# A change to a kernel

A Trainium2 kernel in raw Bass. Each change is traced through the code before it is run; then its result is given, and at the end why.

## The inputs

The reference program's inputs, by name, type and shape:

~~~text
L0_attn_x: float32 [8, 512, 256]
L0_attn_in_proj_w: float32 [256, 1024]
L0_attn_conv_w: float32 [512, 1, 4]
L0_attn_conv_b: float32 [512]
L0_attn_x_proj_w: float32 [512, 160]
L0_attn_dt_proj_w: float32 [128, 512]
L0_attn_dt_proj_b: float32 [512]
L0_attn_out_proj_w: float32 [512, 256]
L0_attn_A_log: float32 [512, 16]
L0_attn_D_param: float32 [512]
L0_ffn_ln1_w: float32 [256]
L0_ffn_ln2_w: float32 [256]
L0_ffn_Wq: float32 [256, 256]
L0_ffn_Wk: float32 [256, 256]
L0_ffn_Wv: float32 [256, 256]
L0_ffn_Wo: float32 [256, 256]
L0_ffn_A: float32 [256, 16]
L0_ffn_B: float32 [16, 1024]
L0_ffn_W_in_base: float32 [1024, 256]
L0_ffn_W_up_base: float32 [1024, 256]
L0_ffn_W_down: float32 [256, 1024]
L1_attn_Wq: float32 [256, 128]
L1_attn_Wk: float32 [256, 128]
L1_attn_Wv: float32 [256, 256]
L1_attn_Wgk1: float32 [256, 16]
L1_attn_Wgk2: float32 [16, 128]
L1_attn_bgk2: float32 [128]
L1_attn_Wg: float32 [256, 256]
L1_attn_g_norm_weight: float32 [64]
L1_attn_Wo: float32 [256, 256]
L1_ffn_router_w: float32 [32, 256]
L1_ffn_gate_w: float32 [32, 96, 256]
L1_ffn_up_w: float32 [32, 96, 256]
L1_ffn_down_w: float32 [32, 256, 96]
~~~

## The kernel

This version passes the check below. Parts that the changes do not touch are left out, as marked.

~~~python
from contextlib import ExitStack
import numpy as np
import concourse.bass as bass
from concourse import mybir
F32 = mybir.dt.float32
BF16 = mybir.dt.bfloat16
ALU = mybir.AluOpType
ACT = mybir.ActivationFunctionType
AX = mybir.AxisListType
P = 128
BATCH, SEQ, HID = 8, 512, 256
NT = SEQ // P
NF = HID // P
INTER, NSTATE, DTRANK, KCONV = 512, 16, 128, 4
NCT = INTER // P
NSSM = DTRANK + 2 * NSTATE
HEADS, HD, RANK, FFN = 16, 16, 16, 1024
HPT = 4
NQT = HEADS // HPT
GH, GK, GV, CHUNK = 4, 32, 64, 64
NCHUNK = SEQ // CHUNK
GHK, GHV = GH * GK, GH * GV
EXPERTS, EI, TOPK = 32, 96, 4
NFT = FFN // P
NMT = EXPERTS * EI // P
# ... lines 26 to 35 stand in the diff
    return AT["units"] + (AT["out"] - 6 - AT["units"]) * unit / (NSTATE // 2 * NCT)
def weave(rest, scan):
    start = next(scan)
# ... lines 39 to 57 left out
class Signal:
    def __init__(self, sem, per, primed=False):
        self.sem, self.per, self.primed = sem, per, primed
    def at(self, turn, k):
        return (turn + 1) * self.per + k if self.primed else turn * self.per + k
class Steps(Signal):
    def __init__(self, sem, name, counted):
        super().__init__(sem, counted.get(name, 1))
        self.n, self.name, self.counted = 0, name, counted
    def step(self, instruction):
        self.n += 1
        return self.n
    def named(self, turn, name):
        return self.at(turn, self.counted.get(name, 1))
# ... lines 72 to 90 stand in the diff
        return self.freed[self.jobs[self.index[key]][1]].sem
    def freed_at(self, turn, key):
# ... lines 93 to 118 stand in the diff
    jobs += [("nT", c, "act") for c in range(NF)]
    jobs += [("low", 0, "act"), ("gk", 0, "act"), ("gq", 0, "act"), ("gkey", 0, "act")]
    jobs += [("gv", i, "dve") for i in range(2)] + [("gg", i, "act") for i in range(2)]
    jobs += [("kdT", 0, "act")]
    jobs += [("dS", c, "dve") for c in range(NCHUNK - 1)] + [("AT", t, "dve") for t in range(NT)]
    jobs += [("GO", t, "act") for t in range(NT)] + [("goT", c, "act") for c in range(NF)]
    jobs += [("gout", i, "dve") for i in range(2)]
# ... lines 126 to 138 stand in the diff
        def sb(name, floats, dt=F32, parts=P):
            used[0] += floats * (2 if dt == BF16 else 4)
            return ctx.enter_context(nc.sbuf_tensor(name, [parts, floats], dt))
        def sem(name):
            return ctx.enter_context(nc.semaphore(name))
# ... lines 144 to 168 left out
        gk2 = sb("gk2", GHK, parts=RANK)
        gnorm = sb("gnorm", GV)
        wo_a = sb("wo_a", NF * RANK)[:, :].rearrange("p (c r) -> p c r", c=NF)
# ... lines 172 to 177 stand in the diff
        expert_starts = sb("expert_starts", NT * EXPERTS)
        select = sb("select", NMT * P, BF16, parts=3 * EXPERTS)
        minus_half = sb("minus_half", 16)
# ... lines 181 to 198 left out
        ssm = decay_all[:, 0:NT * NSSM].rearrange("p (t n) -> p t n", t=NT)
# ... lines 200 to 213 left out
        NSLOT = 3
        wslot = sb("wslot", NSLOT * WT)[:, :].rearrange("p (s n) -> p s n", s=NSLOT)
        R = sb("rest", 20 * SEQ)
        def area(first, n, count=1):
# ... lines 218 to 227 stand in the diff
        oT = xT
        act_gate = area(0, SEQ, 2).rearrange("p (s t) -> p s t", s=2)
        inner = area(2, SEQ, 2).rearrange("p (s t) -> p s t", s=2)
# ... lines 231 to 249 left out
        NE = NT * EXPERTS
        rt = {n: area(4, SEQ, 4)[:, i * NE:(i + 1) * NE] for i, n in
              enumerate(("e", "gt", "eq", "pre", "sel", "lm"))}
# ... lines 253 to 262 stand in the diff
        d_free = Signal(sem("d_free"), NT + 2, primed=True)
        weights_in = sem("weights_in")
# ... lines 265 to 267 left out
        x_in = Signal(sem("x_in"), 16)
        xa_free = Signal(sem("xa_free"), 1, primed=True)
        bc_out = Signal(sem("bc_out"), 16)
        bc_in = [Signal(sem(f"bc_in{i}"), 16 * NSTATE // 4) for i in range(2)]
        pair_used = Signal(sem("pair_used"), NSTATE // 2, primed=True)
        NU = NSTATE // 2 * NCT
        decay_ready = Signal(sem("decay_ready"), NU)
        decay_used = Signal(sem("decay_used"), NU)
        unit_done = Signal(sem("unit_done"), NU)
        unit_added = Signal(sem("unit_added"), NU)
# ... lines 278 to 285 stand in the diff
        sa = Steps(sem("scan_act_steps"), "scan_a", counted)
        rv = Steps(sem("rest_dve_steps"), "rest_v", counted)
        rp = Steps(sem("rest_pool_steps"), "rest_p", counted)
        ra = Steps(sem("rest_act_steps"), "rest_a", counted)
        mark = {}
        bc_dram = nc.dram_tensor("bc_dram", [2 * NSTATE, SEQ], F32).ap()
        def marked(name, k):
            mark[name] = k
            return k
        passed = sem("passed")
        def apart(eng):
            eng.sem_inc(passed, 1)
        block = ctx.enter_context(nc.Block())
        @block.sync
        def _(sp):
            sp.sem_inc(out_stored.sem, out_stored.per)
# ... lines 302 to 307 left out
            def scan_in(turn):
# ... lines 309 to 315 left out
                for pair in range(NSTATE // 2):
                    yield unit_at(NCT * (pair - 1)) + 4 if pair > 1 else AT["dtn"] + 3
                    sp.wait_ge(pair_used.sem, pair_used.at(turn, pair - 1))
                    rows = bc_dram.rearrange("(g n) t -> g n t", g=2)[:, 2 * pair:2 * pair + 2, :]
# ... lines 320 to 336 left out
        def _(pool):
            g = nc.gpsimd
            k = [0]
            def const(ins):
                k[0] += 1
                ins.then_inc(const_steps, 1)
                pool.wait_ge(const_steps, k[0])
            const(g.memset(ident[:, :], 0.0))
            const(g.affine_select(out=ident[:, :], in_=ident[:, :], compare_op=ALU.not_equal, fill=1.0,
                                  base=0, pattern=[[-1, P]], channel_multiplier=1))
            const(g.tensor_copy(ident_b[:, :], ident[:, :]))
# ... lines 348 to 353 stand in the diff
                const(g.affine_select(out=part, in_=part, compare_op=ALU.is_ge, fill=0.0, base=0,
                                      pattern=[[0, GH], [1, CHUNK]], channel_multiplier=-1))
            const(g.memset(blockdiag[:, :], 0.0))
# ... lines 357 to 361 left out
            const(g.memset(expert_starts[:, 0:NE:EXPERTS], 0.0))
            const(g.memset(select[:, :], 0.0))
            for part in range(3):
# ... lines 365 to 370 stand in the diff
                s = steps.step(g.tensor_scalar(out_, in_, scale, eps, ALU.mult, ALU.add).then_inc(steps.sem, 1))
                pool.wait_ge(steps.sem, steps.at(turn, s))
                return steps.step(g.tensor_tensor(out_, out_, minus_half[:, 0:n], ALU.pow).then_inc(steps.sem, 1))
            def scan_part(turn):
# ... lines 375 to 381 left out
                s = sp_.step(g.tensor_scalar(a_ss[:, 0:NT], a_ss[:, 0:NT], 1.0 / DTRANK, 1e-6, ALU.mult, ALU.add).then_inc(sp_.sem, 1))
                s = sp_.step(g.tensor_scalar(a_ss[:, NT:3 * NT], a_ss[:, NT:3 * NT], 1.0 / NSTATE, 1e-6, ALU.mult, ALU.add).then_inc(sp_.sem, 1))
# ... lines 384 to 401 left out
                for unit in range(NU):
                    yield unit_at(unit) + 4
                    c, slot = unit % NCT, unit % 2
                    pool.wait_ge(unit_done.sem, unit_done.at(turn, unit + 1))
                    if unit < NCT:
                        g.tensor_tensor(yacc[:, c], drive[:, slot, 0], drive[:, slot, 1], ALU.add).then_inc(unit_added.sem, 1)
                    else:
                        s = sp_.step(g.tensor_tensor(drive[:, slot, 0], drive[:, slot, 0], drive[:, slot, 1], ALU.add).then_inc(sp_.sem, 1))
                        pool.wait_ge(sp_.sem, sp_.at(turn, s))
                        g.tensor_tensor(yacc[:, c], yacc[:, c], drive[:, slot, 0], ALU.add).then_inc(unit_added.sem, 1)
            def rest_part(turn):
# ... lines 413 to 417 left out
                pool.wait_ge(rp.sem, rp.at(turn, s))
                s = rp.step(g.tensor_tensor(rs2[:, :], rs[:, :], rs[:, :], ALU.mult).then_inc(rp.sem, 1))
                pool.wait_ge(rp.sem, rp.at(turn, s))
                s = rp.step(g.tensor_tensor(rs2[:, :], rs2[:, :], mv[:, :, 1], ALU.mult).then_inc(rp.sem, 1))
                pool.wait_ge(rp.sem, rp.at(turn, s))
                apart(pool)
                marked("rs2", power(rp, turn, rs2[:, :], rs2[:, :], 1.0, 1e-6, NT))
                yield MLP_END - 2
                pool.wait_ge(rv.sem, rv.named(turn, "mv1"))
                apart(pool)
                marked("rs1", power(rp, turn, rs[:, :], mv[:, :, 1], 1.0, 1e-5, NT))
                pool.wait_ge(rv.sem, rv.named(turn, "att_done"))
                apart(pool)
                marked("qbd0", rp.step(g.memset(R[:, 11 * SEQ:15 * SEQ], 0.0).then_inc(rp.sem, 1)))
# ... lines 432 to 434 left out
                s = rp.step(g.tensor_scalar(cs, g_abs, 1.0, -1.0, ALU.add, ALU.add).then_inc(rp.sem, 1))
                pool.wait_ge(ra.sem, ra.named(turn, "g_log"))
                pool.wait_ge(rp.sem, rp.at(turn, s))
                s = rp.step(g.tensor_tensor(cs, g_log, cs, ALU.subtract).then_inc(rp.sem, 1))
                pool.wait_ge(rp.sem, rp.at(turn, s))
                s = rp.step(g.tensor_tensor(cs, cs, g_abs, ALU.add).then_inc(rp.sem, 1))
                pool.wait_ge(rp.sem, rp.at(turn, s))
                marked("g_soft", rp.step(g.tensor_tensor(g_log, cs, g_relu, ALU.add).then_inc(rp.sem, 1)))
# ... lines 443 to 445 left out
                for h in range(GH):
                    rows = slice(h * GK, (h + 1) * GK)
                    s = rp.step(g.tensor_copy(qbd[rows, :, h, :], gq[rows, :].rearrange("p (c i) -> p c i", c=NCHUNK)).then_inc(rp.sem, 1))
                    pool.wait_ge(rp.sem, rp.at(turn, s))
                    apart(pool)
                marked("qbd", s)
                pool.wait_ge(B.freed_sem(("gg", 1)), B.freed_at(turn, ("gg", 1)))
                for t in range(NT):
                    s = rp.step(g.tensor_tensor(gg[:, t].rearrange("p (h n) -> p h n", h=GH), gg[:, t].rearrange("p (h n) -> p h n", h=GH), gnorm[:, :].unsqueeze(1).broadcast_to([P, GH, GV]), ALU.mult).then_inc(rp.sem, 1))
# ... lines 455 to 457 left out
                apart(pool)
                marked("g_rr", power(rp, turn, g_ss[:, :], g_ss[:, :], 1.0 / GV, 1e-5, NT * GH))
                yield GLA + 26
# ... lines 461 to 466 stand in the diff
            with pool.Fori(0, BATCH - 1) as turn:
                weave(rest_part(turn), scan_part(turn + 1))
            for _ in rest_part(BATCH - 1):
                pass
        @block.scalar
        def _(act):
            a = nc.scalar
            act.sem_inc(A.freed["act"].sem, A.freed["act"].per)
            act.sem_inc(B.freed["act"].sem, B.freed["act"].per)
            act.wait_ge(weights_in, 80)
            a.activation(a_neg, a_neg, ACT.Exp).then_inc(prep, 1)
            act.wait_ge(prep, 1)
            a.activation(a_neg, a_neg, ACT.Copy, scale=-1.0).then_inc(prep, 1)
            a.activation(g_nbias[:, :], g_bias, ACT.Copy, scale=-1.0).then_inc(prep, 1)
            act.wait_ge(prep, 3)
            def empty(ring, turn, key, dst, func=ACT.Copy, src=None, **kw):
                act.wait_ge(ring.ready.sem, ring.filled_at(turn, key))
                b = ring.bank(key)
                a.activation(dst, b[:, :] if src is None else src(b), func, **kw).then_inc(ring.freed_sem(key), 1)
            def scan_part(turn):
# ... lines 487 to 501 left out
                for i in range(2):
                    act.wait_ge(A.ready.sem, A.filled_at(turn, ("ssm", i)))
                    b = A.bank(("ssm", i))
                    src = b[:, :].rearrange("p (t n) -> p t n", t=2)[:, :, 0:NSSM]
                    s = sa.step(a.activation(ssm_sq[:, 2 * i:2 * i + 2], src, ACT.Square).then_inc(sa.sem, 1))
                    a.activation(ssm[:, 2 * i:2 * i + 2], src, ACT.Copy).then_inc(A.freed_sem(("ssm", i)), 1)
# ... lines 508 to 521 left out
                for c in range(NCT):
                    act.wait_ge(sa.sem, sa.at(turn, mark[f"sp_exp{c}"]))
                    marked(f"sp_log{c}", sa.step(a.activation(sp_log[:, c], sp_exp[:, c], ACT.Ln, bias=1.0).then_inc(sa.sem, 1)))
                act.wait_ge(sp_.sem, sp_.named(turn, "decay_zero"))
                for unit in range(NU):
                    yield unit_at(unit) - 3
                    pair, c, slot = unit // NCT, unit % NCT, unit % 2
# ... lines 529 to 534 left out
            def rest_part(turn):
                ra.n = 0
                for c in range(NF):
                    act.wait_ge(B.ready.sem, B.filled_at(turn, ("zT", c)))
                    b = B.bank(("zT", c))
                    a.activation(xT[:, c], b[:, :], ACT.Identity, scale=ln1[:, c:c + 1])
                    a.activation(hT[:, c], b[:, :], ACT.Identity, scale=ln2[:, c:c + 1]).then_inc(B.freed_sem(("zT", c)), 1)
# ... lines 542 to 563 stand in the diff
                yield MLP
                for f in range(NFT):
                    act.wait_ge(inner_ready.sem, inner_ready.at(turn, f - 1))
                    act.wait_ge(B.ready.sem, B.filled_at(turn, ("gate", f)))
# ... lines 568 to 575 left out
                act.wait_ge(B.ready.sem, B.filled_at(turn, ("gk", 0)))
                b = B.bank(("gk", 0))
                s = ra.step(a.activation(g_abs, b[:, :], ACT.Abs, bias=g_bias).then_inc(ra.sem, 1))
                a.activation(g_relu, b[:, :], ACT.Relu, bias=g_nbias[:, :], scale=-1.0).then_inc(B.freed_sem(("gk", 0)), 1)
                act.wait_ge(ra.sem, ra.at(turn, s))
                s = marked("g_exp", ra.step(a.activation(g_abs, g_abs, ACT.Exp, scale=-1.0).then_inc(ra.sem, 1)))
# ... lines 582 to 585 left out
                for i in range(2):
                    empty(B, turn, ("gg", i), gg[:, 2 * i:2 * i + 2], ACT.Silu,
                          src=lambda b: b[:, :].rearrange("p (t n) -> p t n", t=2))
# ... lines 589 to 599 left out
                    act.wait_ge(B.ready.sem, B.filled_at(turn, ("GO", t)))
                    b = B.bank(("GO", t))
                    s = ra.step(a.activation(go_sq[:, t], b[:, 0:GHV], ACT.Square).then_inc(ra.sem, 1))
                    a.activation(go[:, t], b[:, 0:GHV], ACT.Copy).then_inc(B.freed_sem(("GO", t)), 1)
# ... lines 604 to 629 left out
        def _(dve):
# ... lines 631 to 637 left out
            def bc2(ap, n):
                return ap.unsqueeze(2).broadcast_to([P, ap.shape[1], n])
# ... lines 640 to 652 left out
            def scan_part(turn):
# ... lines 654 to 675 left out
                dve.wait_ge(A.freed_sem(("ssm", 1)), A.freed_at(turn, ("ssm", 1)))
# ... lines 677 to 687 left out
                for unit in range(NU):
                    yield unit_at(unit)
                    pair, c, slot = unit // NCT, unit % NCT, unit % 2
# ... lines 691 to 716 left out
                for i in range(2):
# ... lines 718 to 720 left out
                    ins = d.tensor_tensor(xa[:, t], xa[:, t], b[:, :].rearrange("p (t n) -> p t n", t=2), ALU.add)
# ... lines 722 to 730 left out
            def rest_part(turn):
                rv.n = 0
                dve.wait_ge(A.freed_sem(("out", 1)), A.freed_at(turn, ("out", 1)))
                s = norm_stats(rv, turn, xa, stats, mv, "mv0")
                dve.wait_ge(rp.sem, rp.named(turn, "rs0"))
# ... lines 736 to 738 left out
                s = rv.step(d.tensor_tensor(xb, xa, nrm, ALU.add).then_inc(rv.sem, 1))
                dve.wait_ge(rv.sem, rv.at(turn, s))
                dve.sem_inc(xa_free.sem, 1)
                dve.wait_ge(rp.sem, rp.named(turn, "rs2"))
                for t in range(NT):
                    s = rv.step(d.tensor_scalar(nrm[:, t], nrm[:, t], rs2[:, t:t + 1], None, ALU.mult).then_inc(rv.sem, 1))
                marked("zn", s)
                yield 2
# ... lines 747 to 787 stand in the diff
                b = B.bank(("hA", 0))
                dve.wait_ge(B.freed_sem(("mod", 0)), B.freed_at(turn, ("mod", 0)))
                ins = d.scalar_tensor_tensor(gmod, tanhT, 0.1, b[0:RANK, :], ALU.mult, ALU.mult)
                ins.then_inc(B.freed_sem(("hA", 0)), 1)
                yield MLP
                for f in range(NFT):
                    dve.wait_ge(B.ready.sem, B.filled_at(turn, ("up", f)))
                    b = B.bank(("up", f))
                    dve.wait_ge(B.freed_sem(("gate", f)), B.freed_at(turn, ("gate", f)))
                    dve.wait_ge(down_done.sem, down_done.at(turn, f - 1))
                    s = rv.step(d.tensor_tensor(inner[:, f % 2], act_gate[:, f % 2], b[:, :], ALU.mult).then_inc(rv.sem, 1))
                    dve.wait_ge(rv.sem, rv.at(turn, s))
                    dve.sem_inc(B.freed["dve"].sem, 1)
                    dve.sem_inc(inner_ready.sem, 1)
# ... lines 802 to 812 left out
                last = cs[:, CHUNK - 1:SEQ:CHUNK]
# ... lines 814 to 829 left out
                for c in range(NCHUNK - 1):
                    dve.wait_ge(B.ready.sem, B.filled_at(turn, ("dS", c)))
                    b = B.bank(("dS", c))
                    ins = d.tensor_tensor(state[:, c + 1], b[:, 0:GHV], blockdiag[:, :], ALU.mult)
# ... lines 834 to 840 left out
                    dve.wait_ge(B.ready.sem, B.filled_at(turn, ("AT", t)))
                    b = B.bank(("AT", t))
                    d.tensor_tensor(at_m[:, t], b[:, 0:GH * CHUNK], tri[:, :], ALU.mult).then_inc(B.freed_sem(("AT", t)), 1)
# ... lines 844 to 850 left out
                    dve.wait_ge(B.freed_sem(("GO", t)), B.freed_at(turn, ("GO", t)))
# ... lines 852 to 866 left out
                dve.wait_ge(B.ready.sem, B.filled_at(turn, ("rt", 0)))
# ... lines 868 to 873 left out
                ins = d.tensor_tensor(by(rt["lm"]), by(b[:, 0:NE]), bc2(top, EXPERTS), ALU.subtract)
                ins.then_inc(B.freed_sem(("rt", 0)), 1)
                dve.wait_ge(B.freed_sem(("rt", 0)), B.freed_at(turn, ("rt", 0)))
# ... lines 877 to 914 left out
                for f in range(NFT, NWT):
# ... lines 916 to 918 left out
                    ins = d.tensor_tensor(act_gate[:, f % 2], act_gate[:, f % 2], b[:, :], ALU.mult)
# ... lines 920 to 939 left out
        def _(pe):
            t_ = nc.tensor
            pe.sem_inc(down_done.sem, down_done.per)
# ... lines 943 to 945 left out
            for c in range(NF):
                for j in range(NF):
                    m = t_.matmul(bank[2][:, c * RANK:(c + 1) * RANK], wo_n[:, j, c * P:(c + 1) * P], mod_a[:, j],
                                  start=(j == 0), stop=(j == NF - 1))
# ... lines 950 to 959 stand in the diff
                filled(ring, m)
            def to_features(ring, turn, name, src):
# ... lines 962 to 975 stand in the diff
                        for c in range(parts):
                            m = t_.matmul(b[:, j * 256:j * 256 + width], src[:, c, t * P:(t + 1) * P], weights[:, c],
                                          start=(c == 0), stop=(c == parts - 1))
                    filled(ring, m)
            def scan_part(turn):
# ... lines 981 to 983 left out
                pe.wait_ge(A.freed_sem(("T", 1)), A.freed_at(turn, ("T", 1)))
# ... lines 985 to 1004 left out
            def down(turn, f, use, first, last):
# ... lines 1006 to 1008 left out
                slot = wslot[:, f % NSLOT]
# ... lines 1010 to 1013 left out
            def mlp_tile(turn, f, src, extra):
                pe.wait_ge(w_in[f % NSLOT].sem, w_in[f % NSLOT].at(turn, 16 * (f // NSLOT + 1)))
                slot = wslot[:, f % NSLOT]
# ... lines 1017 to 1019 left out
            def rest_part(turn):
                pe.wait_ge(rv.sem, rv.named(turn, "zn"))
                to_features(B, turn, "zT", nrm)
                pe.wait_ge(B.freed_sem(("zT", 1)), B.freed_at(turn, ("zT", 1)))
                for i in range(NQT):
                    product(B, turn, ("q", i), [(wq[:, c, i * P:(i + 1) * P], xT[:, c]) for c in range(NF)])
                for i in range(NQT):
                    product(B, turn, ("k", i), [(wk[:, c, i * P:(i + 1) * P], xT[:, c]) for c in range(NF)])
                token_product(B, turn, "v", xT, wv, HID, NF)
# ... lines 1029 to 1059 stand in the diff
                product(B, turn, ("mod", 0), [(wo_a[:, c], oT[:, c]) for c in range(NF)], rows=RANK)
                product(B, turn, ("hA", 0), [(mod_a[:, c], hT[:, c]) for c in range(NF)], rows=RANK)
                yield MLP
                pe.wait_ge(B.freed_sem(("hA", 0)), B.freed_at(turn, ("hA", 0)))
# ... lines 1064 to 1071 left out
                pe.wait_ge(B.freed_sem(("nT", 1)), B.freed_at(turn, ("nT", 1)))
                product(B, turn, ("low", 0), [(g_gk1[:, c], xT[:, c]) for c in range(NF)], rows=RANK)
                pe.wait_ge(B.freed_sem(("low", 0)), B.freed_at(turn, ("low", 0)))
# ... lines 1075 to 1082 left out
                pe.wait_ge(B.freed_sem(("kdT", 0)), B.freed_at(turn, ("kdT", 0)))
                for c in range(NCHUNK - 1):
                    half = slice((c % 2) * CHUNK, (c % 2 + 1) * CHUNK)
# ... lines 1086 to 1092 stand in the diff
                        m = t_.matmul(b[j * CHUNK:(j + 1) * CHUNK, 0:GH * CHUNK], kg[:, c * CHUNK:(c + 1) * CHUNK],
                                      qbd[:, c].rearrange("p h i -> p (h i)"), start=True, stop=True)
                    filled(B, m)
                yield GLA + 13
# ... lines 1097 to 1103 stand in the diff
                        c, half = 2 * t + j, slice(j * CHUNK, (j + 1) * CHUNK)
                        if c:
# ... lines 1106 to 1113 left out
                pe.wait_ge(B.freed_sem(("goT", 1)), B.freed_at(turn, ("goT", 1)))
                token_product(B, turn, "gout", goT, g_o, HID, NF)
                yield GLA + 30
# ... lines 1117 to 1123 stand in the diff
                        m = t_.matmul(b[:, t * EXPERTS:(t + 1) * EXPERTS], xT[:, c, t * P:(t + 1) * P], router[:, c],
                                      start=(c == 0), stop=(c == NF - 1))
# ... lines 1126 to 1147 left out
def kernel(**inputs):
    import concourse.bacc as _bacc
    from concourse.bass_utils import run_bass_kernel_spmd as _run
    get = {k: np.ascontiguousarray(v) for k, v in inputs.items()}
    def rows(a):
# ... lines 1153 to 1182 left out
    for _ in range(2):
# ... lines 1184 to 1189 left out
~~~

## The check

Each version is built for the chip and then run in the instruction-level simulator with its race detector on. The run must end, and the outputs must be finite and agree with the reference within bounds. A version can fail by a data race, a semaphore race, a deadlock, NaN or inf, wrong values, a read of memory that it has not written, or a refusal by the build. The simulator fills memory that was never written with NaN and refuses most reads of bytes that still belong to an earlier tile. The race detector takes semaphore waits and drains, with what follows from them, as order. Queue order serves between TensorE's matmuls and transposes, except in the row-tile case below; on another engine it does not order a compute instruction's write after an earlier compute instruction's read, whatever the distance. It also counts as data races, when nothing orders them, two engines on one PSUM bank and 32-partition quadrant, reads included; two matmuls from different row tiles of one tiling mode into one bank and quadrant; and two Pool instructions in which different Q7 cores both read or both write the same 16 partitions, the cores being counted from each operand's start partition. A wait on an engine's compute instruction covers its earlier compute instructions. Most reads of SBUF or PSUM bytes last written under another tensor's name are refused, padding included.

## Change 1, to the kernel above

~~~diff
--- before.py
+++ after.py
@@ -26,10 +26,14 @@
 NWT = NFT + NMT
 WT = 2 * NF * P + HID
 MASKED = -3.0e38
-ATT, MLP, MLP_END, GLA, MOE, TURN_END = 22, 152, 202, 204, 240, 372
-AT = {"ln": 3, "in": 8, "conv": 14, "u": 36, "ssm": 42, "dtn": 54, "dt": 68, "units": 100, "out": 336, "end": 346}
-def att(i):
-    return ATT + 1.9 * (i + 1)
+ATT, MLP, MLP_END, GLA, MOE, TURN_END = 22, 78, 128, 130, 166, 298
+AT = {"ln": 3, "in": 8, "conv": 14, "u": 26, "ssm": 30, "dtn": 38, "dt": 46, "units": 66, "out": 262, "end": 272}
+NSU, NTU = NT * (NT + 1), 2 * NQT * NT
+LAG = 3
+def att_max(u):
+    return ATT + 0.9 * (u + 1)
+def att_out(u):
+    return ATT + 22 + 0.9 * (u + 1)
 def mlp(f):
     return MLP + 6 * (f + 1) if f < NFT else MOE + 5.4 * (f - NFT + 1)
 def unit_at(unit):
@@ -72,19 +76,23 @@
 class Ring:
     def __init__(self, sem, name, banks, jobs):
         self.banks, self.jobs = banks, jobs
-        self.index = {key: j for j, (key, _) in enumerate(jobs)}
+        self.index = {job[0]: j for j, job in enumerate(jobs)}
         self.ready = Signal(sem(name + "_ready"), len(jobs))
         self.freed = {}
         for e in ("act", "dve"):
-            n = sum(1 for _, c in jobs if c == e)
+            n = sum(1 for job in jobs if job[1] == e)
             if n:
                 self.freed[e] = Signal(sem(f"{name}_freed_{e}"), n, primed=True)
-        self.count, seen = [], {"act": 0, "dve": 0}
-        for _, e in jobs:
+        self.count, self.slots, seen, at = [], [], {"act": 0, "dve": 0}, 0
+        for _, e, width in jobs:
             seen[e] += 1
             self.count.append(seen[e])
+            first = at % len(banks)
+            assert first + width <= len(banks)
+            self.slots.append(range(first, first + width))
+            at += width
     def bank(self, key):
-        return self.banks[self.index[key] % len(self.banks)]
+        return self.banks[self.slots[self.index[key]][0]]
     def filled_at(self, turn, key):
         return self.ready.at(turn, self.index[key] + 1)
     def freed_sem(self, key):
@@ -93,26 +101,23 @@
         j = self.index[key]
         return self.freed[self.jobs[j][1]].at(turn, self.count[j])
     def before(self, key):
-        j, n = self.index[key], len(self.banks)
-        if j >= n:
-            return j - n, False
-        return max(i for i in range(len(self.jobs)) if i % n == j), True
-    def last_sem(self, key):
-        return self.freed[self.jobs[self.before(key)[0]][1]].sem
-    def last_at(self, turn, key):
-        j, earlier = self.before(key)
-        signal = self.freed[self.jobs[j][1]]
-        return signal.at(turn, self.count[j] - (signal.per if earlier else 0))
+        j, found = self.index[key], {}
+        for slot in self.slots[j]:
+            mine = [i for i, slots in enumerate(self.slots) if slot in slots]
+            here = [i for i in mine if i < j]
+            last = (0, here[-1]) if here else (-1, mine[-1])
+            e = self.jobs[last[1]][1]
+            found[e] = max(found.get(e, last), last)
+        return found
+    def room(self, turn, key):
+        return [(self.freed[e].sem, self.freed[e].at(turn, self.count[i] + ago * self.freed[e].per))
+                for e, (ago, i) in self.before(key).items()]
 def rest_jobs():
     jobs = [("zT", c, "act") for c in range(NF)]
     jobs += [("q", i, "act") for i in range(NQT)] + [("k", i, "dve") for i in range(NQT)]
     jobs += [("v", i, "dve") for i in range(2)]
-    n = NT * HEADS
-    for i in range(n + 2):
-        if i < n:
-            jobs.append(("S", i, "act"))
-        if i >= 2:
-            jobs.append(("PT", i - 2, ("act", "dve")[i % 2]))
+    jobs += [("S", u, "dve", 2) for u in range(NSU)] + [("nmT", i, "dve") for i in range(NQT)]
+    jobs += [("ST", u, "act", 2) for u in range(NTU)] + [("OT", i, "dve") for i in range(NQT)]
     jobs += [("oT", c, "act") for c in range(NF)] + [("mod", 0, "act"), ("hA", 0, "dve")]
     for f in range(NFT):
         jobs += [("gate", f, "act"), ("up", f, "dve")]
@@ -126,13 +131,13 @@
     jobs += [("mT", c, "act") for c in range(NF)] + [("rt", 0, "dve"), ("wT", 0, "act")]
     for f in range(NFT, NWT):
         jobs += [("gate", f, "act"), ("up", f, "dve"), ("share", f, "dve")]
-    return [((name, i), e) for name, i, e in jobs]
+    return [((job[0], job[1]), job[2], job[3] if len(job) > 3 else 1) for job in jobs]
 def scan_jobs():
     jobs = [("T", c, "act") for c in range(NF)] + [("hid", c, "act") for c in range(NCT)]
     jobs += [("gate", c, "act") for c in range(NCT)] + [("ssm", i, "act") for i in range(2)]
     jobs += [("dtT", 0, "act"), ("bcT", 0, "act")] + [("dtp", c, "act") for c in range(NCT)]
     jobs += [("out", i, "dve") for i in range(2)]
-    return [((name, i), e) for name, i, e in jobs]
+    return [((name, i), e, 1) for name, i, e in jobs]
 def build(nc, counted, x, w, wt, mod_b, wo, g_gk2, g_norm, out):
     with ExitStack() as ctx:
         used = [0]
@@ -172,6 +177,8 @@
         ident = sb("ident", P)
         ident_b = sb("ident_b", P, BF16)
         causal = sb("causal", P, BF16)
+        causal_t = sb("causal_t", P, BF16)
+        k_one = sb("k_one", 1)
         tri = sb("tri", GH * CHUNK)
         blockdiag = sb("blockdiag", GHV)
         chunk_starts = sb("chunk_starts", SEQ)
@@ -218,10 +225,11 @@
             return R[:, first * SEQ:first * SEQ + n * count]
         qT = area(0, SEQ, NQT).rearrange("p (c t) -> p c t", c=NQT)
         kT = area(4, SEQ, NQT).rearrange("p (c t) -> p c t", c=NQT)
-        v = area(8, HID, NT).rearrange("p (t d) -> p t d", t=NT)
-        NPS = 3
-        prob = area(10, SEQ, NPS).rearrange("p (s t) -> p s t", s=NPS)
-        probT = area(13, SEQ, NPS).rearrange("p (s t) -> p s t", s=NPS)
+        HW = P // HPT
+        vaug = area(8, HEADS * HW, NT).rearrange("p (t h d) -> p t h d", t=NT, h=HEADS)
+        NPT = 4
+        probT = area(12, 2 * SEQ, NPT).rearrange("p (s r q) -> p s r q", s=NPT, r=2)
+        nmax = area(12, NQT * SEQ).rearrange("p (t i m) -> p t i m", t=NT, i=NQT)
         gmod = area(16, SEQ)[0:RANK, :]
         tanhT = area(17, SEQ)[0:RANK, :]
         o_tok = nrm
@@ -253,10 +261,15 @@
         stats = sb("stats", NT * 6)[:, :].rearrange("p (t n) -> p t n", t=NT)
         mv = sb("mv", NT * 2)[:, :].rearrange("p (t n) -> p t n", t=NT)
         rs, rs2 = sb("rs", NT), sb("rs2", NT)
-        neg_max, prob_sum = sb("neg_max", NT * HEADS), sb("prob_sum", NT * HEADS)
+        maxima = sb("maxima", NT * HEADS * NT)[:, :].rearrange("p (t r i j) -> p t r i j", t=NT, r=HPT, i=NQT)
+        prob_sum = sb("prob_sum", NT * HEADS)[:, :].rearrange("p (i t r) -> p i t r", i=NQT, t=NT)
         g_ss = sb("g_ss", NT * GH)
         small = sb("small", 16 * NT)
-        bank = [ctx.enter_context(nc.psum_tensor(f"bank{i}", [P, 512], F32)) for i in range(8)]
+        psum = ctx.enter_context(nc.psum_tensor("bank", [P, 8 * 512], F32))
+        bank = [psum[:, i * 512:(i + 1) * 512] for i in range(8)]
+        def banks(key):
+            first = 2 + B.slots[B.index[key]][0]
+            return psum[:, first * 512:(first + 2) * 512].rearrange("p (r n) -> p r n", r=2)
         A = Ring(sem, "scan_bank", bank[0:2], scan_jobs())
         B = Ring(sem, "rest_bank", bank[2:6], rest_jobs())
         D = bank[6:8]
@@ -278,8 +291,8 @@
         w_in = [Signal(sem(f"w_in{i}"), 16 * len(range(i, NWT, NSLOT))) for i in range(NSLOT)]
         down_done = Signal(sem("down_done"), NWT, primed=True)
         inner_ready = Signal(sem("inner_ready"), NWT, primed=True)
-        pv_done = Signal(sem("pv_done"), NT * HEADS)
-        max_ready = Signal(sem("max_ready"), NT * HEADS)
+        cleared = Signal(sem("cleared"), 1, primed=True)
+        pv_done = Signal(sem("pv_done"), NTU)
         out_stored = Signal(sem("out_stored"), 16, primed=True)
         sv = Steps(sem("scan_dve_steps"), "scan_v", counted)
         sp_ = Steps(sem("scan_pool_steps"), "scan_p", counted)
@@ -348,6 +361,15 @@
             const(g.memset(causal[:, :], 0.0))
             const(g.affine_select(out=causal[:, :], in_=causal[:, :], compare_op=ALU.is_ge, fill=MASKED,
                                   base=0, pattern=[[-1, P]], channel_multiplier=1))
+            const(g.memset(causal_t[:, :], 0.0))
+            const(g.affine_select(out=causal_t[:, :], in_=causal_t[:, :], compare_op=ALU.is_ge, fill=MASKED,
+                                  base=0, pattern=[[1, P]], channel_multiplier=-1))
+            const(g.memset(k_one[:, :], 0.0))
+            for r in range(HPT):
+                const(g.affine_select(out=k_one[:, :], in_=k_one[:, :], compare_op=ALU.not_equal, fill=1.0,
+                                      base=-(r * HW + HD), pattern=[[0, 1]], channel_multiplier=1))
+            const(g.memset(area(8, 2 * SEQ, 4), 0.0))
+            const(g.memset(vaug[:, :, :, HD:HD + 1], 1.0))
             const(g.memset(tri[:, :], 1.0))
             for half in range(2):
                 part = tri[half * CHUNK:(half + 1) * CHUNK, :].rearrange("p (h i) -> p h i", h=GH)
@@ -365,6 +387,7 @@
                 rows = select[part * EXPERTS:(part + 1) * EXPERTS, :].rearrange("p (e i) -> p e i", e=EXPERTS)
                 const(g.affine_select(out=rows, in_=rows, compare_op=ALU.not_equal, fill=1.0, base=0,
                                       pattern=[[-1, EXPERTS], [0, EI]], channel_multiplier=1))
+            pool.sem_inc(cleared.sem, 1)
             g.memset(minus_half[:, :], -0.5).then_inc(consts, 1)
             pool.wait_ge(consts, 1)
             def power(steps, turn, out_, in_, scale, eps, n):
@@ -461,6 +484,10 @@
                 pool.wait_ge(rv.sem, rv.named(turn, "mv2"))
                 apart(pool)
                 marked("rsm", power(rp, turn, rs[:, :], mv[:, :, 1], 1.0, 1e-5, NT))
+                s = rp.step(g.memset(area(8, 2 * SEQ, 4), 0.0).then_inc(rp.sem, 1))
+                pool.wait_ge(rp.sem, rp.at(turn, s))
+                apart(pool)
+                g.memset(vaug[:, :, :, HD:HD + 1], 1.0).then_inc(cleared.sem, 1)
                 yield TURN_END
             for _ in scan_part(0):
                 pass
@@ -542,22 +569,21 @@
                 for i in range(NQT):
                     empty(B, turn, ("q", i), qT[:, i], scale=HD ** -0.5)
                 yield ATT
-                n = NT * HEADS
-                for i in range(n + 2):
-                    if i < n:
-                        width = (i // HEADS + 1) * P
-                        if i >= NPS:
-                            act.wait_ge(B.ready.sem, B.filled_at(turn, ("PT", i - NPS)))
-                        act.wait_ge(max_ready.sem, max_ready.at(turn, i + 1))
-                        b = B.bank(("S", i))
-                        a.activation(prob[:, i % NPS, 0:width], b[:, 0:width], ACT.Exp, bias=neg_max[:, i:i + 1], accum_out=prob_sum[:, i:i + 1]).then_inc(B.freed_sem(("S", i)), 1)
-                    if i >= 2 and i % 2 == 0:
-                        j = i - 2
-                        width = (j // HEADS + 1) * P
-                        if j >= NPS:
-                            act.wait_ge(pv_done.sem, pv_done.at(turn, j - NPS + 1))
-                        empty(B, turn, ("PT", j), probT[:, j % NPS, 0:width], src=lambda b: b[:, 0:width])
-                    yield att(i)
+                def heads_out(i):
+                    act.wait_ge(pv_done.sem, pv_done.at(turn, 2 * NT * (i + 1)))
+                    a.activation(qT[:, i], D[i % 2], ACT.Copy).then_inc(d_free.sem, 1)
+                for u in range(NTU):
+                    yield att_out(u)
+                    j = u // 2 % NT
+                    if u >= NPT:
+                        act.wait_ge(pv_done.sem, pv_done.at(turn, u - NPT + 1))
+                    act.wait_ge(B.ready.sem, B.filled_at(turn, ("ST", u)))
+                    a.activation(probT[:, u % NPT, :, 0:SEQ - j * P], banks(("ST", u))[:, :, 0:SEQ - j * P], ACT.Exp)\
+                        .then_inc(B.freed_sem(("ST", u)), 1)
+                    if u % (2 * NT) == NPT - 1 and u > NPT:
+                        heads_out(u // (2 * NT) - 1)
+                yield att_out(NTU) + 2
+                heads_out(NQT - 1)
                 for c in range(NF):
                     empty(B, turn, ("oT", c), oT[:, c])
                 empty(B, turn, ("mod", 0), tanhT, ACT.Tanh, src=lambda b: b[0:RANK, :])
@@ -747,41 +773,40 @@
                 for i in range(NQT):
                     dve.wait_ge(B.ready.sem, B.filled_at(turn, ("k", i)))
                     b = B.bank(("k", i))
-                    d.tensor_copy(kT[:, i], b[:, :]).then_inc(B.freed_sem(("k", i)), 1)
+                    d.tensor_scalar(kT[:, i], b[:, :], k_one[:, :], None, ALU.add).then_inc(B.freed_sem(("k", i)), 1)
+                dve.wait_ge(cleared.sem, cleared.at(turn, 0))
                 for i in range(2):
                     dve.wait_ge(B.ready.sem, B.filled_at(turn, ("v", i)))
                     b = B.bank(("v", i))
-                    d.tensor_copy(v[:, 2 * i:2 * i + 2], b[:, :].rearrange("p (t n) -> p t n", t=2)).then_inc(B.freed_sem(("v", i)), 1)
+                    d.tensor_copy(vaug[:, 2 * i:2 * i + 2, :, 0:HD], b[:, :].rearrange("p (t h d) -> p t h d", t=2, h=HEADS)).then_inc(B.freed_sem(("v", i)), 1)
                 yield ATT
-                n = NT * HEADS
-                def query_tile(t):
-                    h = slice(t * HEADS, (t + 1) * HEADS)
-                    dve.wait_ge(pv_done.sem, pv_done.at(turn, (t + 1) * HEADS))
-                    s = rv.step(d.reciprocal(prob_sum[:, h], prob_sum[:, h]).then_inc(rv.sem, 1))
+                u = 0
+                for t in range(NT):
+                    for j in range(t + 1):
+                        for half in range(2):
+                            dve.wait_ge(B.ready.sem, B.filled_at(turn, ("S", u)))
+                            d.tensor_reduce(maxima[:, t, 2 * half:2 * half + 2, :, j], banks(("S", u)).rearrange("p r (i k) -> p r i k", i=NQT),
+                                            AX.X, ALU.max).then_inc(B.freed_sem(("S", u)), 1)
+                            yield att_max(u)
+                            u += 1
+                dve.wait_ge(B.freed_sem(("S", NSU - 1)), B.freed_at(turn, ("S", NSU - 1)))
+                for t in range(NT):
+                    s = rv.step(d.tensor_reduce(nmax[:, t, :, HD:P:HW].rearrange("p i r -> p r i"), maxima[:, t, :, :, 0:t + 1],
+                                                AX.X, ALU.max, negate=True).then_inc(rv.sem, 1))
+                marked("nmax", s)
+                for i in range(NQT):
+                    dve.wait_ge(B.ready.sem, B.filled_at(turn, ("nmT", i)))
+                    d.tensor_tensor(qT[:, i], qT[:, i], B.bank(("nmT", i)), ALU.add).then_inc(B.freed_sem(("nmT", i)), 1)
+                yield att_out(NTU) + 3
+                for i in range(NQT):
+                    dve.wait_ge(B.ready.sem, B.filled_at(turn, ("OT", i)))
+                    b = B.bank(("OT", i)).rearrange("p (t r n) -> p t r n", t=NT, r=HPT)
+                    s = rv.step(d.reciprocal(prob_sum[:, i], b[:, :, :, HD]).then_inc(rv.sem, 1))
                     dve.wait_ge(rv.sem, rv.at(turn, s))
-                    s = rv.step(d.tensor_tensor(o_tok[:, t].rearrange("p (h n) -> p h n", h=HEADS), D[t % 2][:, 0:HID].rearrange("p (h n) -> p h n", h=HEADS), bc2(prob_sum[:, h], HD), ALU.mult).then_inc(rv.sem, 1))
+                    s = rv.step(d.tensor_tensor(o_tok[:, :, i * HPT * HD:(i + 1) * HPT * HD].rearrange("p t (r d) -> p t r d", r=HPT), b[:, :, :, 0:HD],
+                                                prob_sum[:, i].unsqueeze(3).broadcast_to([P, NT, HPT, HD]), ALU.mult).then_inc(rv.sem, 1))
                     dve.wait_ge(rv.sem, rv.at(turn, s))
-                    dve.sem_inc(d_free.sem, 1)
-                    return s
-                for i in range(n + 2):
-                    if i < n:
-                        width = (i // HEADS + 1) * P
-                        dve.wait_ge(B.ready.sem, B.filled_at(turn, ("S", i)))
-                        b = B.bank(("S", i))
-                        d.tensor_reduce(neg_max[:, i:i + 1], b[:, 0:width], AX.X, ALU.max, negate=True)\
-                            .then_inc(max_ready.sem, 1)
-                    if i >= 2 and i % 2 == 1:
-                        j = i - 2
-                        width = (j // HEADS + 1) * P
-                        if j >= NPS:
-                            dve.wait_ge(pv_done.sem, pv_done.at(turn, j - NPS + 1))
-                        dve.wait_ge(B.ready.sem, B.filled_at(turn, ("PT", j)))
-                        b = B.bank(("PT", j))
-                        d.tensor_copy(probT[:, j % NPS, 0:width], b[:, 0:width]).then_inc(B.freed_sem(("PT", j)), 1)
-                    if i >= HEADS + 4 and (i - 4) % HEADS == 0:
-                        query_tile((i - 4) // HEADS - 1)
-                    yield att(i)
-                s = query_tile(NT - 1)
+                    dve.sem_inc(B.freed_sem(("OT", i)), 1)
                 marked("att_done", s)
                 yield MLP - 3
                 dve.wait_ge(B.ready.sem, B.filled_at(turn, ("hA", 0)))
@@ -950,10 +975,13 @@
             m.then_inc(prep, 1)
             pe.wait_ge(consts, 1)
             pe.wait_ge(prep, 5)
+            def room(ring, turn, key):
+                for freed, value in ring.room(turn, key):
+                    pe.wait_ge(freed, value)
             def filled(ring, m):
                 m.then_inc(ring.ready.sem, 1)
             def transposes(ring, turn, key, blocks):
-                pe.wait_ge(ring.last_sem(key), ring.last_at(turn, key))
+                room(ring, turn, key)
                 b = ring.bank(key)
                 for cols, src in blocks:
                     m = t_.transpose(b[0:src.shape[1], cols], src, ident[0:src.shape[0], 0:src.shape[0]])
@@ -962,14 +990,14 @@
                 for c in range(NF):
                     transposes(ring, turn, (name, c), [(slice(t * P, (t + 1) * P), src[:, t, c * P:(c + 1) * P]) for t in range(NT)])
             def product(ring, turn, key, pairs, rows=P, cols=slice(0, 512)):
-                pe.wait_ge(ring.last_sem(key), ring.last_at(turn, key))
+                room(ring, turn, key)
                 b = ring.bank(key)
                 for i, (lhsT, rhs) in enumerate(pairs):
                     m = t_.matmul(b[0:rows, cols], lhsT, rhs, start=(i == 0), stop=(i == len(pairs) - 1))
                 filled(ring, m)
             def token_product(ring, turn, name, src, weights, width, parts):
                 for i in range(2):
-                    pe.wait_ge(ring.last_sem((name, i)), ring.last_at(turn, (name, i)))
+                    room(ring, turn, (name, i))
                     b = ring.bank((name, i))
                     for j in range(2):
                         t = 2 * i + j
@@ -1029,31 +1057,54 @@
                 yield ATT
                 pe.wait_ge(B.freed_sem(("q", NQT - 1)), B.freed_at(turn, ("q", NQT - 1)))
                 pe.wait_ge(B.freed_sem(("v", 1)), B.freed_at(turn, ("v", 1)))
-                n = NT * HEADS
-                for i in range(n + 3):
-                    if i < n:
-                        t, h = i // HEADS, i % HEADS
-                        rows, width = slice(32 * (h % HPT), 32 * (h % HPT) + HD), (t + 1) * P
-                        pe.wait_ge(B.last_sem(("S", i)), B.last_at(turn, ("S", i)))
-                        b = B.bank(("S", i))
-                        t_.matmul(b[:, 0:width], qT[rows, h // HPT, t * P:width], kT[rows, h // HPT, 0:width], start=True, stop=False)
-                        filled(B, t_.matmul(b[:, t * P:width], ident_b[:, :], causal[:, :], start=False, stop=True))
-                    if 2 <= i < n + 2:
-                        j = i - 2
-                        pe.wait_ge(B.freed_sem(("S", j)), B.freed_at(turn, ("S", j)))
-                        transposes(B, turn, ("PT", j), [(slice(k * P, (k + 1) * P), prob[:, j % NPS, k * P:(k + 1) * P])
-                                                       for k in range(j // HEADS + 1)])
-                    if i >= 3:
-                        j = i - 3
-                        t, h = j // HEADS, j % HEADS
-                        if h == 0:
-                            pe.wait_ge(d_free.sem, d_free.at(turn, max(0, t - 1)))
-                        pe.wait_ge(B.freed_sem(("PT", j)), B.freed_at(turn, ("PT", j)))
-                        for k in range(t + 1):
-                            m = t_.matmul(D[t % 2][:, h * HD:(h + 1) * HD], probT[:, j % NPS, k * P:(k + 1) * P],
-                                          v[:, k, h * HD:(h + 1) * HD], start=(k == 0), stop=(k == t))
+                u = 0
+                for t in range(NT):
+                    for j in range(t + 1):
+                        for half in range(2):
+                            room(B, turn, ("S", u))
+                            b = banks(("S", u))
+                            if j == t:
+                                for k in range(2):
+                                    t_.matmul(b[:, k], ident_b[:, :], causal[:, :].unsqueeze(1).broadcast_to([P, NQT, P]), start=True, stop=True)
+                            for i in range(NQT):
+                                for k in range(2):
+                                    rows = slice((2 * half + k) * HW, (2 * half + k + 1) * HW)
+                                    m = t_.matmul(b[:, k, i * P:(i + 1) * P], qT[rows, i, t * P:(t + 1) * P], kT[rows, i, j * P:(j + 1) * P],
+                                                  start=(j < t and i == 0), stop=True, skip_group_check=True)
+                            filled(B, m)
+                            yield att_max(u)
+                            u += 1
+                pe.wait_ge(rv.sem, rv.named(turn, "nmax"))
+                for i in range(NQT):
+                    transposes(B, turn, ("nmT", i), [(slice(t * P, (t + 1) * P), nmax[:, t, i]) for t in range(NT)])
+                pe.wait_ge(B.freed_sem(("nmT", NQT - 1)), B.freed_at(turn, ("nmT", NQT - 1)))
+                for u in range(NTU + LAG):
+                    if u < NTU:
+                        i, j, half = u // (2 * NT), u // 2 % NT, u % 2
+                        room(B, turn, ("ST", u))
+                        b = banks(("ST", u))
+                        for k in range(2):
+                            t_.matmul(b[:, k, 0:P], ident_b[:, :], causal_t[:, :], start=True, stop=True)
+                        for k in range(2):
+                            rows = slice((2 * half + k) * HW, (2 * half + k + 1) * HW)
+                            m = t_.matmul(b[:, k, 0:SEQ - j * P], kT[rows, i, j * P:(j + 1) * P], qT[rows, i, j * P:SEQ], start=False, stop=True, skip_group_check=True)
+                        filled(B, m)
+                    if u >= LAG:
+                        w = u - LAG
+                        i, j, half = w // (2 * NT), w // 2 % NT, w % 2
+                        if w % (2 * NT) == 0:
+                            pe.wait_ge(d_free.sem, d_free.at(turn, max(0, i - 1)))
+                        pe.wait_ge(B.freed_sem(("ST", w)), B.freed_at(turn, ("ST", w)))
+                        for k in range(2):
+                            r = 2 * half + k
+                            m = t_.matmul(D[i % 2][r * HW:(r + 1) * HW, j * P:SEQ], vaug[:, j, i * HPT + r], probT[:, w % NPT, k, 0:SEQ - j * P],
+                                          start=(j == 0), stop=True, skip_group_check=True)
                         m.then_inc(pv_done.sem, 1)
-                    yield att(i)
+                    yield att_out(u)
+                for i in range(NQT):
+                    pe.wait_ge(d_free.sem, d_free.at(turn, i + 1))
+                    transposes(B, turn, ("OT", i), [(slice(t * P, (t + 1) * P), qT[:, i, t * P:(t + 1) * P]) for t in range(NT)])
+                yield att_out(NTU) + 3
                 pe.wait_ge(rv.sem, rv.named(turn, "att_done"))
                 to_features(B, turn, "oT", o_tok)
                 pe.wait_ge(B.freed_sem(("oT", 1)), B.freed_at(turn, ("oT", 1)))
@@ -1086,7 +1137,7 @@
                     product(B, turn, ("dS", c), [(kd_tok[half, c // 2], gv[half, c // 2])], cols=slice(0, GHV))
                 pe.wait_ge(rp.sem, rp.named(turn, "qbd"))
                 for t in range(NT):
-                    pe.wait_ge(B.last_sem(("AT", t)), B.last_at(turn, ("AT", t)))
+                    room(B, turn, ("AT", t))
                     b = B.bank(("AT", t))
                     for j in range(2):
                         c = 2 * t + j
@@ -1097,7 +1148,7 @@
                 pe.wait_ge(rv.sem, rv.named(turn, "states"))
                 for t in range(NT):
                     pe.wait_ge(B.freed_sem(("AT", t)), B.freed_at(turn, ("AT", t)))
-                    pe.wait_ge(B.last_sem(("GO", t)), B.last_at(turn, ("GO", t)))
+                    room(B, turn, ("GO", t))
                     b = B.bank(("GO", t))
                     apart(pe)
                     for j in range(2):
@@ -1117,7 +1168,7 @@
                 pe.wait_ge(rv.sem, rv.named(turn, "mn"))
                 to_features(B, turn, "mT", nrm)
                 pe.wait_ge(B.freed_sem(("mT", 1)), B.freed_at(turn, ("mT", 1)))
-                pe.wait_ge(B.last_sem(("rt", 0)), B.last_at(turn, ("rt", 0)))
+                room(B, turn, ("rt", 0))
                 b = B.bank(("rt", 0))
                 for t in range(NT):
                     for c in range(NF):
~~~

### Trace

1. The hunks, in order.
   - Constants: `ATT..TURN_END` and `AT` are rescaled; `NSU`=20, `NTU`=32, `LAG`=3.
   - `Ring`: jobs carry a width; `before`/`room` replace `last_sem`/`last_at`. The S and PT jobs become S (width 2, dve), nmT, ST (width 2, act) and OT.
   - SBUF: `causal_t`, `k_one`, `maxima`; `vaug` in R 8..12, `probT` in 12..20, `nmax` in 12..16 (units of SEQ).
   - PSUM: one tensor of 8 banks. Semaphores: `cleared` is new, `max_ready` is gone, `pv_done` counts 32.
   - Pool: new constants, and a clear late in each turn.
   - ACT: exp over two banks, and `heads_out`. DVE: two-level maxima, the nmT add, normalisation from OT. PE: S, nmT, ST/PV, OT.

2. Ring slots. Before S come 2+4+4+2=12 jobs, so S starts at slot 0. 20 S jobs take 40 slots (52), nmT brings 56, ST 64 more (120), OT 124. No width-2 job starts at slot 3, so the assert holds. S even gets banks 2,3 and S odd gets 4,5; ST does the same. `before` takes the last user per slot, at turn 0 or -1, and `room` subtracts `per` for the earlier turn. For S0 the last users are DVE jobs, and the larger count covers both. The consumers free in job order: DVE k, v, S, nmT, OT, hA; ACT q, ST, oT, mod. The room values agree.

3. Do different row tiles meet in one bank and quadrant? S uses `rows` of head r=2*half+k in bank k of the pair. Even u has half 0, so bank 2 sees only rows 0:32 and bank 3 only 32:64; banks 4,5 see 64:96 and 96:128. ST has the same mapping. The mask matmul contracts 128 rows, another tiling mode, and the same engine issues it. No two row tiles of one mode share a bank and quadrant without a consumer wait between.

4. Written bits in S. For j==t the mask writes all 512 columns with start=True and the scores add. For j<t, i=0 has start=True on columns 0:128 and clears the bank's bits; i=1..3 find clear bits and overwrite, as the Trainium skill's PSUM page states. In ST the mask starts the bank on columns 0:128; the score matmul with start=False adds there and overwrites the remaining columns. Both give the intended sums.

5. PV. The output is `D[i % 2][r*HW:(r+1)*HW, j*P:SEQ]`, 32 partitions, one quadrant per r, and the contraction is all 128 rows. start=(j==0) clears only its own quadrant of the bank and writes all 512 columns. j=1 adds on 128:512, j=3 on 384:512, with `probT` width SEQ-j*P matching. All four quadrants are filled before `heads_out` reads D.

6. Mask direction: `causal_t` keeps q-p>=0, where p is the key. Correct for key-major scores. `k_one` is 1 where p=32r+16, for r=0..3. `kT` gains that row by a legal DVE tensor_scalar from one PSUM input and a [P,1] pointer.

7. Are unwritten columns of `nmax` read? DVE writes only columns 16,48,80,112 of each 128, but the transposes read all 128. Who writes the rest? `const(g.memset(area(8, 2 * SEQ, 4), 0.0))` spans 8 SEQ from 8, hence 8..16, covering both `vaug` (2048 floats) and `nmax` (2048). The same memset returns each turn, after GLA and `probT` have dirtied the area. The read is of zeros, and adding them to qT's other rows is harmless.

8. Rows 17..31 of each head group now enter the contraction, and row 16 of `kT` must be zero before `k_one` is added. They come from the padding columns of `wq`/`wk`, which the printed lines do not show. Those columns were already read by the q and k products, so they hold written data; whether zero is in omitted lines.

9. `cleared`: primed with per 1, so `at(turn,0)`=turn+1. Pool gives 1 in the prologue, after const waits; turn 0's second memset gives 2, wanted by turn 1. DVE waits before writing `vaug`; PE waits for v freed, so the ones column is ordered too. Is the later clear racing with GLA readers? It follows the wait on `mv2`; gout precedes that statistic, and PE's AT, GO and goT reads precede gout. Any MoE buffer in 8..16 would be hit, but the printed `rt` lies in 4..8 and the remaining areas are left out.

10. DVE maxima: input [P,2,4,128], output [P,2,4]. The wait on `S` NSU-1 covers all 20 writes. The second reduce takes [P,4,4,t+1] into r,i order with negate. At t=0 only j=0 is read, so no unwritten maxima are touched. nmT's transpose puts -max on partition 32r+16. The qT add waits on nmT ready, after every PE read of qT for S; ST then waits on the last nmT free.

11. `probT` slots: slots 0,1 overlap `nmax`, but ST ready follows PE's nmT transposes in queue order. At u=4 ACT waits pv_done 1; PE gives it in iteration 3. At u=31 it wants 28, given in iteration 30. PE iteration u wants ST u-2 freed, then ST u-3. No cycle. The later `gmod`/`tanhT` writes follow mod, hence all PV.

12. `d_free`, per 6. i=0 and i=1 want at(turn,0). i=2 (w=16, u=19) wants +1, from `heads_out(0)` at ACT u=11, which needs pv_done 8 (w=7, PE iteration 10). i=3 at u=27 wants +2, from u=19. The last is after the loop, value 32. ACT gives 4 and the two MLP/MoE increments stay; those follow PE's wait for +4, so the two incrementing engines are ordered. `heads_out` overwrites qT[:, i] after every ST reader of i, and reads the D bank which PV i+1 does not write.

13. OT waits d_free +1..+4, then DVE reads [P,4,4] at column HD, reciprocates, waits, multiplies PSUM by a broadcast SBUF operand, waits, frees. Heads land at i*64+r*16, the old order. `prob_sum` has 64 floats, 16 per i.

14. Could the rescheduled weave deadlock? PE waits nmax at 40.0, where DVE issues it after its own att_max(19)=40. PE at 75.5 waits ACT's 75.7; DVE takes OT at 76.7. Unit step falls from 7.19 to 5.94, so two slots less Pool's +4 leave 7.9. Pool blocks at 126 for mv1 near 128: DVE units through 10 (125.4) need Pool unit 8 (117.5), already past. The later parts keep their mutual distances, though several yields are omitted.

15. Space: +256+4+1024-256 bytes, small. Semaphore count is unchanged. The multi-bank reads by DVE and ACT are permitted: the Trainium skill's errata page says one instruction may read several PSUM banks.

16. Weighing: no printed line leads to a failure. The riskiest new access is the full-width transpose of `nmax`, closed by `g.memset(area(8, 2 * SEQ, 4), 0.0)` with `cleared`. What remains is unseen MoE placement in 8..16, the weight padding, and the tighter weave. The forecast is a pass.

Verdict before the run: it passes the check (chance of passing: 77 in 100).

### Result

The version passed the check. It also gave the right result on a Trainium2 chip.

## Why change 1 passed

A near version produced NaN or inf:

~~~text
NonfiniteError: dt.float32@bank_set+1024:[[4096, 128], [1, 1024]]_acted has 755 nonfinite elements, 0.576019287109375%
~~~

From that version to this one (the hunks that bear on the fault; 2 others are left out):

~~~diff
--- before.py
+++ after.py
@@ -178,4 +178,5 @@
         ident_b = sb("ident_b", P, BF16)
         causal = sb("causal", P, BF16)
+        causal_t = sb("causal_t", P, BF16)
         k_one = sb("k_one", 1)
         tri = sb("tri", GH * CHUNK)
@@ -362,4 +362,7 @@
             const(g.affine_select(out=causal[:, :], in_=causal[:, :], compare_op=ALU.is_ge, fill=MASKED,
                                   base=0, pattern=[[-1, P]], channel_multiplier=1))
+            const(g.memset(causal_t[:, :], 0.0))
+            const(g.affine_select(out=causal_t[:, :], in_=causal_t[:, :], compare_op=ALU.is_ge, fill=MASKED,
+                                  base=0, pattern=[[1, P]], channel_multiplier=-1))
             const(g.memset(k_one[:, :], 0.0))
             for r in range(HPT):
@@ -443,11 +446,4 @@
                 apart(pool)
                 marked("rs2", power(rp, turn, rs2[:, :], rs2[:, :], 1.0, 1e-6, NT))
-                for u in range(NTU):
-                    yield att_out(u) + 0.9
-                    pool.wait_ge(B.freed_sem(("ST", u)), B.freed_at(turn, ("ST", u)))
-                    apart(pool)
-                    own = probT[:, u % NPT, :, 0:P]
-                    g.affine_select(out=own, in_=own, compare_op=ALU.is_ge, fill=0.0, base=0, pattern=[[0, 2], [1, P]],
-                                    channel_multiplier=-1).then_inc(masked.sem, 1)
                 yield MLP_END - 2
                 pool.wait_ge(rv.sem, rv.named(turn, "mv1"))
@@ -1089,6 +1085,8 @@
                         b = banks(("ST", u))
                         for k in range(2):
+                            t_.matmul(b[:, k, 0:P], ident_b[:, :], causal_t[:, :], start=True, stop=True)
+                        for k in range(2):
                             rows = slice((2 * half + k) * HW, (2 * half + k + 1) * HW)
-                            m = t_.matmul(b[:, k, 0:SEQ - j * P], kT[rows, i, j * P:(j + 1) * P], qT[rows, i, j * P:SEQ], start=True, stop=True)
+                            m = t_.matmul(b[:, k, 0:SEQ - j * P], kT[rows, i, j * P:(j + 1) * P], qT[rows, i, j * P:SEQ], start=False, stop=True, skip_group_check=True)
                         filled(B, m)
                     if u >= LAG:
~~~

The easy place to break is the Exp on key-major scores. `nmax` is the negated maximum over allowed keys only, since S covers j <= t and its diagonal carries `causal`. A future key's score minus that maximum has no upper bound, so its exponential can overflow fp32.

In this version PE first writes `causal_t` into `b[:, k, 0:P]` with `start=True`. The score matmul uses `start=False`: it adds where the written bits are set and overwrites the later columns, as the Trainium skill's PSUM page states. Exp then sees about -3.0e38 for future keys and gives 0.

The near version used `start=True` for the scores and zeroed future entries with Pool's `affine_select` only after Exp. Its message names a `[4096, 128], [1, 1024]` pattern ending in `_acted`, at `bank_set+1024`, with 755 nonfinite elements. That is likely the two-bank `ST` activation, judged by its 1024 elements per partition; the message names no instruction. The stop is at the activation, so the later select could not help. Whether the select would have cleaned those values on a chip is not run. The rule comes from the code and the message: with a maximum over allowed keys only, put the mask in the exponent before Exp.

The trace in hindsight. Steps 4 and 6 carried the forecast: the mask is in the bank before the scores are added, and it keeps q-p>=0. The trace never asked whether Exp stays finite on masked keys when the maximum covers allowed keys alone, which is the near version's fault. Step 16 ranked the `nmax` transpose as riskiest instead. Steps 8, 9 and 14 rested partly on left-out lines: the weight padding, other users of areas 8 to 16, and the omitted yields, with "mv1 near 128" a guess. The passing run settles these for the simulator, and the chip gave the right result.

To carry over. When softmax scores are recomputed in another layout with a maximum taken over allowed keys only, check that the mask is added before the exponential. Zeroing the masked entries afterwards leaves the exponential itself free to overflow.
